# A change to a kernel

A Trainium2 kernel in raw Bass. Each change is traced through the code before it is run; then its result is given, and at the end why.

## The inputs

From the reference program:

~~~python
kernel_name = 'mk_flamingo_gated_d4_seqx_r4_73cd3e'
~~~

The reference program's inputs, by name, type and shape:

~~~text
x: float32 [16, 128, 256]
ctx_1024: float32 [16, 128, 256]
mask_BxSxS2_ik1: int32 [16, 128, 128]
g_xattn: float32 [4]
g_ffn: float32 [4]
L0_ffn_norm1_w: float32 [256]
L0_ffn_Wq: float32 [256, 256]
L0_ffn_Wk: float32 [256, 64]
L0_ffn_Wv: float32 [256, 64]
L0_ffn_Wo: float32 [256, 256]
L0_ffn_norm2_w: float32 [256]
L0_ffn_router_w: float32 [256, 8]
L0_ffn_router_b: float32 [8]
L0_ffn_W1: float32 [8, 256, 1024]
L0_ffn_b1: float32 [8, 1024]
L0_ffn_W2: float32 [8, 256, 1024]
L0_ffn_b2: float32 [8, 1024]
L0_ffn_W3: float32 [8, 1024, 256]
L0_ffn_b3: float32 [8, 256]
L1_xattn_Wq: float32 [256, 256]
L1_xattn_bq: float32 [256]
L1_xattn_Wk: float32 [256, 256]
L1_xattn_bk: float32 [256]
L1_xattn_Wv: float32 [256, 256]
L1_xattn_bv: float32 [256]
L1_xattn_Wo: float32 [256, 256]
L1_xattn_bo: float32 [256]
L1_ffn_sg_w: float32 [512, 256]
L1_ffn_su_w: float32 [512, 256]
L1_ffn_sd_w: float32 [256, 512]
L1_ffn_router_w: float32 [8, 256]
L1_ffn_routing_bias: float32 [8]
L1_ffn_wg: float32 [8, 512, 256]
L1_ffn_wu: float32 [8, 512, 256]
L1_ffn_wd: float32 [8, 256, 512]
L2_xattn_w_sim: float32 [768]
L2_xattn_b_sim: float32 [1]
L2_xattn_W_qv: float32 [1024, 256]
L2_xattn_b_qv: float32 [256]
L2_ffn_clip_x: float32 [1]
L2_ffn_clip_down: float32 [1]
L2_ffn_w_gate: float32 [704, 256]
L2_ffn_w_up: float32 [704, 256]
L2_ffn_w_down: float32 [256, 704]
L3_xattn_gamma: float32 [256]
L3_xattn_beta: float32 [256]
L3_ffn_Wg: float32 [4, 256]
L3_ffn_bg: float32 [4]
L3_ffn_Wi: float32 [1024, 256]
L3_ffn_Wo: float32 [256, 1024]
L3_ffn_A: float32 [4, 4, 256]
L3_ffn_B: float32 [4, 1024, 4]
~~~

## The kernel

This version passes the check below. Parts that the changes do not touch are left out, as marked.

~~~python
from contextlib import ExitStack
import numpy as np
import concourse.bass as bass
from concourse import mybir
ALU = mybir.AluOpType
ACT = mybir.ActivationFunctionType
AX = mybir.AxisListType.X
F32 = mybir.dt.float32
BF16 = mybir.dt.bfloat16
F32R = mybir.dt.float32r
I32 = mybir.dt.int32
U32 = mybir.dt.uint32
B, S, D = 16, 128, 256
P = 128
KD = D // P
T = B * S
NH, DH = 16, 16
# ... lines 18 to 23 left out
BANK = 512
NB = 8
ROUND = 12582912.0
SLOTS = 256
ROUTED = (2 * T + 8 * (SLOTS - 1)) // SLOTS
# ... lines 29 to 48 left out
    def __init__(self, eng, sem):
        self.eng, self.sem, self.n = eng, sem, 0
    def step(self, ins):
        ins.then_inc(self.sem, 1)
        self.n += 1
    def wait(self):
        self.eng.wait_ge(self.sem, self.n)
def build(nc, I, out):
# ... lines 57 to 59 left out
    def sb_in(ctx, name, shape, dt=F32):
        return ctx.enter_context(nc.sbuf_tensor(name, shape, dt))
# ... lines 62 to 71 left out
    with top:
        X = sb_in(top, "X", [P, B, D])
        Z = sb_in(top, "Z", [P, B, D])
        CONST = sb_in(top, "CONST", [P, C_END])
        IDB = sb_in(top, "IDB", [P, P], BF16)
        GATES = sb_in(top, "GATES", [P, 8])
        STATS = sb_in(top, "STATS", [P, B, 6])
        MV = sb_in(top, "MV", [P, B, 2])
        RSTD = sb_in(top, "RSTD", [P, B])
        SMALL = sb_in(top, "SMALL", [P, 4, B])
        PS = top.enter_context(nc.psum_tensor("PS", [P, NB, BANK], F32))
        TOKENS = nc.dram_tensor("rows_by_token", (T, D), F32, kind="Internal").ap()
        YT = nc.dram_tensor("results_by_choice", (2 * T + ROUTED * SLOTS, D), F32, kind="Internal").ap()
        ZT = None
# ... lines 86 to 89 left out
        IDENT = CONST[:, C_IDENT:C_IDENT + P]
# ... lines 91 to 94 left out
        CTX = sb_in(context, "CTX", [P, B, D])
        CTXT = sb_in(context, "CTXT", [P, KD, T])
        def stats(b, src):
            return nc.vector.bn_stats(STATS[:, b, :], src[:, b, :])
# ... lines 99 to 101 left out
            s_xs, s_gate = sem("x_stats"), sem("gates_done")
# ... lines 103 to 114 left out
                def _(act):
                    act.wait_ge(s_const, 48)
                    nc.scalar.activation(GATES[:, :], GATES[:, :], ACT.Tanh).then_inc(s_gate, 1)
# ... lines 118 to 130 left out
        def pair_target(dst, i):
            return dst[:, :, 2 * i * S:(2 * i + 2) * S].rearrange("p k (b s) -> p k b s", b=2)
# ... lines 133 to 138 left out
        def layernorm(tag, rms=False, src=None, have_stats=False, turned=False, loads=()):
            src = X if src is None else src
            s_stats, s_var, s_sd, s_ok, s_zd, s_za, s_tr, s_td, s_ta, s_ld = (
                sem(f"{tag}_{n}") for n in ("stats", "var", "sd", "rstd", "z_dve", "z_act", "turned",
                                            "zt_dve", "zt_act", "loaded"))
# ... lines 144 to 212 left out
                    def deviation(h):
                        act.wait_ge(s_var, h + 1)
                        nc.scalar.activation(SMALL[:, 1, half(h)], SMALL[:, 0, half(h)], ACT.Sqrt).then_inc(s_sd, 1)
# ... lines 216 to 238 left out
            s_tr, s_even, s_odd, s_ld = (sem(f"{tag}_{n}") for n in ("turned", "out_dve", "out_act", "loaded"))
# ... lines 240 to 249 left out
                def _(pe):
                    for i in range(pairs):
                        turn_pair(i, src, ident).then_inc(s_tr, 1)
                @block.vector
                def _(dve):
                    for i in range(0, pairs, 2):
                        dve.wait_ge(s_tr, i + 1)
                        nc.vector.tensor_copy(pair_target(dst, i), pair_bank(i, src.dtype)).then_inc(s_even, 1)
                @block.scalar
                def _(act):
                    for i in range(1, pairs, 2):
                        act.wait_ge(s_tr, i + 1)
                        nc.scalar.copy(pair_target(dst, i), pair_bank(i, src.dtype)).then_inc(s_odd, 1)
        def project(tag, W, sources, jobs_of, ones=None, loads=(), combine=None):
# ... lines 264 to 304 left out
                def _(act):
                    run = empties(act, "act", s_act)
                    for n in range(BLOCKS):
                        run(n)
# ... lines 309 to 320 left out
                def _(pool):
                    if ones is not None:
                        nc.gpsimd.memset(ones, 1.0).then_inc(s_one, 1)
        def cols_job(src, at, dst, c, n, bias=None):
# ... lines 325 to 330 left out
        def values_job(src, at, V, heads, n, r, bias=None):
# ... lines 332 to 358 left out
                        def x_stats(j):
                            dve.wait_ge(s_x, j + 1)
                            for b in (2 * j, 2 * j + 1):
                                stats(b, X).then_inc(s_st, 1)
# ... lines 363 to 503 left out
        def l0_attention():
            layernorm("l0a_ln", rms=True, have_stats=True)
            with ExitStack() as c:
                new_zt(c)
                AO = sb_in(c, "l0a_AO", [P, B, D])
                with ExitStack() as c2:
# ... lines 510 to 512 left out
                    with ExitStack() as c3:
                        W = sb_in(c3, "l0a_W", [P, KD, 2 * D + NG * DH])
                        XR = AO
                        with ExitStack() as c4:
# ... lines 517 to 523 left out
                            with nc.Block() as block:
# ... lines 525 to 534 left out
                                HB = B // 2
# ... lines 536 to 601 left out
                    def add_h(j, bank):
                        return nc.vector.tensor_tensor(Z[:, j, :], bank[:, 0:D], Z[:, j, :], ALU.add)
# ... lines 604 to 607 left out
        def rows_out(tag, W, srcT, empty, then, K=KD):
# ... lines 609 to 621 left out
                def _(dve):
                    for j in range(B):
                        dve.wait_ge(s_full, j + 1)
                        empty(j, PS[:, j % NB, :]).then_inc(s_empty, 1)
# ... lines 626 to 631 left out
                        then(j).then_inc(s_then, 1)
# ... lines 633 to 674 stand in the diff
                        if b >= NB:
                            pe.wait_ge(s_x, b - NB + 1)
                        for n, (t, k) in enumerate(feats):
                            ins = nc.tensor.matmul(PS[:, b % NB, 0:D], t[:, k, b * S:(b + 1) * S], W[:, n, :],
                                                   start=(n == 0), stop=(n == len(feats) - 1))
                        ins.then_inc(s_full, 1)
                @block.gpsimd
                def _(pool):
                    pool.wait_ge(s_gb, 1)
                    for b in range(B):
                        nc.gpsimd.tensor_tensor(X[:, b, :], X[:, b, :], BIAS, ALU.add).then_inc(s_xb, 1)
                @block.vector
                def _(dve):
                    def x_stats(b):
                        dve.wait_ge(s_x, b + 1)
                        stats(b, X).then_inc(s_st, 1)
# ... lines 691 to 700 left out
        def top_two(s_chain_name, c, dve, SRC, M8, IX, IXF, OH, experts):
# ... lines 702 to 710 left out
            for k in range(2):
                c.step(nc.vector.tensor_tensor(
# ... lines 713 to 719 stand in the diff
                M8 = sb_in(c, f"{tag}_M8", [P, B, 8])
# ... lines 721 to 745 left out
                s_log, s_dve, s_sel, s_rank, s_logit, s_gate, s_iota, s_a, s_rows, s_oa, s_ob, s_op, s_oc, s_tab = (
# ... lines 747 to 752 stand in the diff
                logits = PS[:, 0, 0:B * E8].rearrange("p (b e) -> p b e", e=E8)
                rank = PS[:, 1, 0:B * E8].rearrange("p (b e) -> p b e", e=E8)
                sums = PS[:, 2, 0:B * E8].rearrange("p (b e) -> p b e", e=E8)
                with nc.Block() as block:
                    @block.tensor
                    def _(pe):
                        for b in range(B):
                            for k in range(KD):
# ... lines 761 to 770 stand in the diff
                                pe.wait_ge(s_op, n // QN + 1)
# ... lines 772 to 781 stand in the diff
                        nc.gpsimd.iota(IOTA_T[:, :], pattern=[[1, expert_tiles]], base=0, channel_multiplier=0,
# ... lines 783 to 790 left out
                        for q in range(4):
                            pool.wait_ge(s_oa, q + 1)
                            nc.gpsimd.tensor_tensor(
                                OV[:, quarter(q), 1, :], OA[:, quarter(q), :],
                                CODE[:, quarter(q)].rearrange("p (n o) -> p n o", o=1).broadcast_to([P, QN, CH]),
# ... lines 796 to 810 stand in the diff
                        dve.wait_ge(s_log, 1)
# ... lines 812 to 881 left out
                        c.step(nc.vector.tensor_reduce(TEF[:, :], CMP[:, :, :], AX, ALU.add))
                        c.step(nc.vector.tensor_tensor(
# ... lines 884 to 890 stand in the diff
                        for k in range(2):
# ... lines 892 to 927 left out
            def __init__(self, c, tag):
                self.TOKEN = sb_in(c, f"{tag}_TOKEN", [P, self.CHUNKS], U32)
                self.CHOICE = sb_in(c, f"{tag}_CHOICE", [P, self.CHUNKS], U32)
        class ExpertWeights:
# ... lines 932 to 951 left out
            def first_tiles(self, sp):
                for j in range(2):
                    e = self.expert(sp, 0, j)
                    self.up(sp, e, j)
# ... lines 956 to 962 stand in the diff
            R = SLOTS // P
            RING = 4
            tiles = ROUTED
# ... lines 966 to 969 left out
            with ExitStack() as c:
                UH = sb_in(c, f"{tag}_UH", [P, RING, KD, 2, P], F32R)
                UL = sb_in(c, f"{tag}_UL", [P, RING, KD, 2, P], F32R)
                DH = sb_in(c, f"{tag}_DH", [P, RING, D], F32R)
                DL = sb_in(c, f"{tag}_DL", [P, RING, D], F32R)
# ... lines 975 to 990 stand in the diff
                 s_ycopy) = (sem(f"{tag}_{n}") for n in (
                     "up_high", "up_low", "down_high", "down_low", "turned", "cols_high", "cols_low", "up_done",
# ... lines 993 to 1012 left out
                with nc.Block() as block:
                    @block.sync
                    def _(sp):
# ... lines 1016 to 1028 left out
                        def down_bias(i, j):
                            e = weights.expert(sp, i, j)
                            if begun(i, j, 2):
# ... lines 1032 to 1037 stand in the diff
                    @block.tensor
                    def _(pe):
# ... lines 1040 to 1081 left out
                        def tile(i, j):
                            for f in range(NF):
                                up(i, j, f)
                                if begun(i, j, 1):
# ... lines 1086 to 1091 stand in the diff
                            down(*LAST, f)
                    @block.scalar
                    def _(act):
# ... lines 1095 to 1124 left out
                        def cols_high(i, j):
                            act.wait_ge(s_turn, 2 * i + j + 1)
                            nc.scalar.copy(CH[:, j % 2, :, :], cols_v(tb(j))).then_inc(s_ch, 1)
                        def tile(i, j):
                            for f in range(NF):
# ... lines 1130 to 1132 left out
                                if chunk_begun(i, j, f, 1):
                                    hidden_high(i, j, f - 1)
# ... lines 1135 to 1142 stand in the diff
                        for f in range(2, NF):
                            down_high(*LAST, f)
                    @block.vector
                    def _(dve):
# ... lines 1147 to 1193 left out
                        def tile(i, j):
                            for f in range(NF):
# ... lines 1196 to 1201 left out
                                if f == NF // 2 and exists(i, j + 1):
# ... lines 1203 to 1208 stand in the diff
                        out_rows(*BEFORE_LAST)
# ... lines 1210 to 1257 left out
        class Combine:
            RING = 8
# ... lines 1260 to 1270 left out
            def x_stats(self, dve, b):
                dve.wait_ge(self.s_used, 2 * b + 2)
                stats(b, X).then_inc(self.s_st, 1)
# ... lines 1274 to 1284 left out
            def end(self, dve):
                self.x_stats(dve, B - 1)
        def l0_moe():
# ... lines 1288 to 1293 stand in the diff
                                        (I["l0_b12"], I["l0_b3_rows"]))
                with ExitStack() as c2:
                    new_zt(c2)
                    XN = sb_in(c2, "l0m_XN", [P, B, D])
# ... lines 1298 to 1305 stand in the diff
                            sp.dma_start(N2[:, :], I["norm2_rows"]).then_inc(s_w, 16)
# ... lines 1307 to 1313 stand in the diff
                            nc.scalar.activation(SMALL[:, 2, :], SMALL[:, 1, :], ACT.Sqrt).then_inc(s_sd, 1)
                            for i in range(B // 2):
                                act.wait_ge(s_tr, i + 1)
                                nc.scalar.copy(pair_target(ZT, i), pair_bank(i, F32)).then_inc(s_zt, 1)
                        @block.tensor
                        def _(pe):
                            for i in range(B // 2):
                                pe.wait_ge(s_n, 2 * i + 2)
                                turn_pair(i, XN, IDENT).then_inc(s_tr, 1)
                        @block.vector
                        def _(dve):
                            nc.vector.tensor_scalar(SMALL[:, 1, :], SMALL[:, 0, :], 1.0 / D, RMS_EPS,
                                                    ALU.mult, ALU.add).then_inc(s_st, 1)
                            dve.wait_ge(s_sd, 1)
                            nc.vector.reciprocal(SMALL[:, 3, :], SMALL[:, 2, :]).then_inc(s_st, 1)
                            dve.wait_ge(s_st, 2)
                            dve.wait_ge(s_w, 48)
                            for b in range(B):
# ... lines 1332 to 1351 stand in the diff
                TAB = SlotTables(c, "l1m")
                TE = sb_in(c, "l1m_TE", [P, ROUTED], I32)
                new_zt(c)
                shared = SharedExpert(c, "l1m_sh", 512, 5)
                with ExitStack() as c1:
                    weights = ExpertWeights(c1, "l1m_e", 512, I["l1_up"], I["l1_down"], TE, None)
                    with ExitStack() as c2:
                        RW = sb_in(c2, "l1m_RW", [P, KD, 8])
                        RB = sb_in(c2, "l1m_RB", [P, 8])
                        SU = sb_in(c2, "l1m_SU", [P, KD, 2, 512])
                        SD = sb_in(c2, "l1m_SD", [P, 4, D])
                        layernorm("l1m_ln", have_stats=True, turned=True, loads=[
# ... lines 1364 to 1371 stand in the diff
        class SharedExpert:
            def __init__(self, c, tag, FF, gate):
                self.FF, self.gate = FF, gate
                self.UH, self.UL = (sb_in(c, f"{tag}_U{n}", [P, KD, 2, FF], F32R) for n in "HL")
                self.DH, self.DL = (sb_in(c, f"{tag}_D{n}", [P, FF // P, D], F32R) for n in "HL")
            def run(self, tag, lo, hi, split=None, on_sp=None, combine=None):
                UH, UL, DH, DL = self.UH, self.UL, self.DH, self.DL
                NF, TOK = self.FF // P, 256
# ... lines 1380 to 1398 left out
                        def _(sp):
                            if on_sp is not None:
                                on_sp(sp)
# ... lines 1402 to 1518 left out
        def rows_softmax(tag, QT, extra_col, E, NMAX, mask=None, scale=1.0):
# ... lines 1520 to 1587 left out
                def _(dve):
                    copies(dve, 0, nc.vector.tensor_copy)
                @block.scalar
                def _(act):
                    copies(act, 1, nc.scalar.copy)
# ... lines 1593 to 1779 left out
                        def deviation(n, lo, hi):
                            act.wait_ge(s_var, n)
                            nc.scalar.activation(SMALL[:, 1, lo:hi], SMALL[:, 0, lo:hi], ACT.Sqrt).then_inc(s_sd, 1)
# ... lines 1783 to 1837 left out
                        def normalise(b):
                            nc.vector.tensor_scalar(Z[:, b, :], X[:, b, :], MV[:, b, 0:1], RSTD[:, b:b + 1],
                                                    ALU.subtract, ALU.mult).then_inc(s_zd, 1)
                        def columns(b):
                            dve.wait_ge(s_tr, b + 1)
                            nc.vector.tensor_copy(ZT[:, :, tok(b)], zbank(b)).then_inc(s_zt, 1)
# ... lines 1844 to 1878 left out
                        def x_stats(b):
                            dve.wait_ge(s_x, b + 1)
                            stats(b, X).then_inc(s_xst, 1)
# ... lines 1882 to 1937 left out
                def _(pool):
                    nc.gpsimd.partition_all_reduce(OUT[:, 2:3], PM, P, bass.bass_isa.ReduceOp.max).then_inc(s_ar, 1)
# ... lines 1940 to 1977 left out
                        def _(pool):
                            nc.gpsimd.memset(ONES[:, :], 1.0).then_inc(s_one, 1)
                            nc.gpsimd.memset(RND[:, :], ROUND).then_inc(s_one, 1)
                        @block.scalar
                        def _(act):
                            nc.scalar.activation(CL[:, :], CL[:, :], ACT.Exp, scale=-1.0).then_inc(s_cl, 1)
# ... lines 1984 to 2225 left out
                        def deviation(n, lo, hi):
                            act.wait_ge(s_var, n)
                            nc.scalar.activation(SMALL[:, 1, lo:hi], SMALL[:, 0, lo:hi], ACT.Sqrt).then_inc(s_sd, 1)
# ... lines 2229 to 2232 left out
                        def columns(b):
                            act.wait_ge(s_tr, b + 1)
                            nc.scalar.copy(ZT[:, :, tok(b)], zbank(b)).then_inc(s_zta, 1)
# ... lines 2236 to 2273 left out
                        def normalise(b):
                            nc.vector.tensor_scalar(Z[:, b, :], X[:, b, :], MV[:, b, 0:1], RSTD[:, b:b + 1],
                                                    ALU.subtract, ALU.mult).then_inc(s_zd, 1)
# ... lines 2277 to 2281 left out
                        def columns(b):
                            dve.wait_ge(s_tr, b + 1)
                            nc.vector.tensor_copy(ZT[:, :, tok(b)], zbank(b)).then_inc(s_ztd, 1)
# ... lines 2285 to 2299 left out
                        def x_stats(b):
                            dve.wait_ge(s_x, b + 1)
                            stats(b, X).then_inc(s_xst, 1)
# ... lines 2303 to 2334 left out
        def l3_ffn():
            FF, E4, RK = 1024, 4, 4
            NF = FF // P
            NBK, R = T // BANK, BANK // P
            FIRST = R
            RING, HELD = 6, 4
            RS = 2 * 32 + E4 * RK
            NG3 = E4 + E4 * RK
            with ExitStack() as c:
# ... lines 2344 to 2365 left out
                ONES = sb_in(c, "l3f_ONES", [P, P])
# ... lines 2367 to 2373 stand in the diff
                names_ = ("small_loaded", "wi_loaded", "wo_loaded", "steps", "x_stats", "var", "sd", "rstd", "z_dve", "z_act",
                          "turned", "zt_dve", "zt_act", "low", "logits", "exp", "zeroed", "chosen", "weights_high", "bm_high",
# ... lines 2376 to 2378 left out
                (s_ld, s_wi, s_wo, s_st, s_xs, s_var, s_sd, s_ok, s_zd, s_za, s_tr, s_ztd, s_zta, s_l, s_lg, s_ex, s_one, s_lo,
                 s_wh, s_bh, s_wl, s_bl, s_dg, s_pc, s_cp, s_ch, s_cl, s_p1, s_p2, s_h1, s_h2, s_h, s_hh, s_hl, s_o, s_x,
                 s_gw, s_out, s_rt) = (sem(f"l3f_{n}") for n in names_)
# ... lines 2382 to 2393 left out
                with nc.Block() as block:
# ... lines 2395 to 2407 left out
                    def _(pe):
# ... lines 2409 to 2440 left out
                        def first(u):
                            n, f = units[u]
# ... lines 2443 to 2449 stand in the diff
                            for p, (w, x, k) in enumerate(passes):
# ... lines 2451 to 2504 left out
                    def _(act):
                        def deviation(n, lo, hi):
                            act.wait_ge(s_var, n)
                            nc.scalar.activation(SMALL[:, 1, lo:hi], SMALL[:, 0, lo:hi], ACT.Sqrt).then_inc(s_sd, 1)
# ... lines 2509 to 2512 left out
                        def columns(i):
                            act.wait_ge(s_tr, i + 1)
                            nc.scalar.copy(pair_target(ZT, i), turn_bank(i)).then_inc(s_zta, 1)
# ... lines 2516 to 2518 left out
                        def cols_high(n):
# ... lines 2520 to 2523 left out
                            nc.scalar.copy(CH[:, n % 2, :, :], ZT[:, :, n * BANK:(n + 1) * BANK]).then_inc(s_ch, 1)
                        def copy_piece(q):
                            n, what = q // 3, q % 3
                            act.wait_ge(s_pc, q + 1)
                            cols = slice(n * BANK, (n + 1) * BANK)
# ... lines 2529 to 2536 stand in the diff
                            if u >= HELD:
                                act.wait_ge(s_h, u - HELD + 1)
                            nc.scalar.activation(HA(u), PS[:, u % 4, :], ACT.Relu).then_inc(s_h1, 1)
                        def hidden_high(u):
# ... lines 2541 to 2543 left out
                            nc.scalar.copy(HH[:, u % RING, :], HR(u)).then_inc(s_hh, 1)
# ... lines 2545 to 2611 left out
                        def normalise(b):
                            nc.vector.tensor_scalar(Z[:, b, :], X[:, b, :], MV[:, b, 0:1], RSTD[:, b:b + 1],
                                                    ALU.subtract, ALU.mult).then_inc(s_zd, 1)
                        def columns(i):
                            dve.wait_ge(s_tr, i + 1)
                            nc.vector.tensor_copy(pair_target(ZT, i), turn_bank(i)).then_inc(s_ztd, 1)
# ... lines 2618 to 2751 left out
        for n, steps in enumerate(layers):
# ... lines 2753 to 2758 left out
def kernel(**inputs):
# ... lines 2760 to 2764 left out
    rows = lambda v: _np.ascontiguousarray(_np.broadcast_to(v.reshape(1, -1), (P, v.size)))
    cols = lambda v: v.reshape(-1, P).T
    arrays = {
# ... lines 2768 to 2775 left out
        "wk_rep": _np.repeat(a["L0_ffn_Wk"].reshape(D, NG, 1, DH), NH // NG, axis=2).reshape(D, D),
# ... lines 2777 to 2783 stand in the diff
        e, _, _, ff = w.shape
        return w.reshape(e, KD, P, 2, ff).transpose(0, 2, 1, 3, 4)
    def down(w):
        e, ff, _ = w.shape
# ... lines 2788 to 2832 left out
~~~

## The check

Each version is built for the chip and then run in the instruction-level simulator with its race detector on. The run must end, and the outputs must be finite and agree with the reference within bounds. A version can fail by a data race, a semaphore race, a deadlock, NaN or inf, wrong values, a read of memory that it has not written, or a refusal by the build. The simulator fills memory that was never written with NaN and refuses most reads of bytes that still belong to an earlier tile.

## Change 1, to the kernel above

~~~diff
--- before.py
+++ after.py
@@ -633,42 +633,190 @@
         carried = ExitStack()
         l1 = {}
         def l1_tiles():
-            for name, shape in (("V", [P, B, NH, DH + 1]), ("KT", [P, KD, T]),
-                                ("BC", [P, 2, KD]),
-                                ("BR", [P, 2, D])):
+            for name, shape in (("V", [P, B, NH, DH + 1]), ("BC", [P, 2, KD]), ("WKV", [P, KD, 2 * D])):
                 l1[name] = sb_in(carried, f"l1a_{name}", shape)
-        def l1_keys_values(combine):
+            l1["KT"] = CTX.rearrange("p b d -> p (b d)").rearrange("p (k t) -> p k t", k=KD)
+        class KeysValues:
+            UNITS = ([("k", 0), ("v", 0), ("k", 1), ("k", 2), ("k", 3), ("k", 4), ("v", 1), ("v", 2), ("v", 3),
+                      ("k", 5), ("k", 6), ("k", 7)] + [("v", b) for b in range(4, B)])
+            LOGITS, RANKS, TABLE, EXPERTS, BEHIND = (0, 2), (2, 6), (6, 9), (9, 16), 16
+            def __init__(self, tag, lo, hi):
+                self.lo, self.hi = lo, hi
+                self.s_full, self.s_out = sem(f"{tag}_full"), sem(f"{tag}_out")
+            def bank(self, u):
+                return PS[:, 4 + u % 4, :]
+            def pe(self, pe, lo, hi):
+                for u in range(lo, hi):
+                    what, n = self.UNITS[u]
+                    if u - self.lo >= 4:
+                        pe.wait_ge(self.s_out, u - self.lo - 3)
+                    for k in range(KD):
+                        if what == "k":
+                            block, c = n // KD, n % KD
+                            ins = nc.tensor.matmul(self.bank(u), l1["WKV"][:, k, c * P:(c + 1) * P],
+                                                   CTXT[:, k, block * BANK:(block + 1) * BANK],
+                                                   start=(k == 0), stop=(k == KD - 1))
+                        else:
+                            ins = nc.tensor.matmul(self.bank(u)[:, 0:D], CTXT[:, k, n * S:(n + 1) * S],
+                                                   l1["WKV"][:, k, D:2 * D], start=(k == 0), stop=(k == KD - 1))
+                    ins.then_inc(self.s_full, 1)
+            def act(self, act, lo, hi):
+                for u in range(lo, hi):
+                    what, n = self.UNITS[u]
+                    act.wait_ge(self.s_full, u - self.lo + 1)
+                    if what == "k":
+                        block, c = n // KD, n % KD
+                        ins = nc.scalar.activation(l1["KT"][:, c, block * BANK:(block + 1) * BANK], self.bank(u),
+                                                   ACT.Identity, bias=l1["BC"][:, 1, c:c + 1])
+                    else:
+                        ins = nc.scalar.copy(l1["V"][:, n, :, 0:DH],
+                                             self.bank(u)[:, 0:D].rearrange("p (h e) -> p h e", e=DH))
+                    ins.then_inc(self.s_out, 1)
+            def end(self, eng):
+                eng.wait_ge(self.s_out, self.hi - self.lo)
+        def l1_queries(QT, WO, BO):
+            GR, GB = 4, 4
             with ExitStack() as c:
-                W = sb_in(c, "l1a_WKV", [P, KD, 2 * D])
-                project("l1a_kv", W[:, :, :], [CTXT], lambda n: (
-                    [cols_job(0, 0, l1["KT"], k, n, l1["BC"][:, 1, :]) for k in range(KD)]
-                    + [values_job(0, D, l1["V"], NH, n, r, l1["BR"][:, 0, :]) for r in range(BANK // S)]),
-                    ones=l1["V"][:, :, :, DH], combine=combine,
-                    loads=[(W[:, :, i * D:(i + 1) * D], I[f"l1_w{w}_t"].rearrange("(k p) n -> p k n", p=P))
-                           for i, w in enumerate("kv")]
-                    + [(l1["BC"][:, :, :], I["l1_bias_cols"]), (l1["BR"][:, :, :], I["l1_bias_rows"])])
+                GA = sb_in(c, "l1a_GA", [P, B, 2, D])
+                WQ = sb_in(c, "l1a_WQ", [P, KD, D])
+                BV = sb_in(c, "l1a_BV", [P, KD, P])
+                W12 = l1["W12"]
+                kv = KeysValues("l1a_kv2", KeysValues.BEHIND, len(KeysValues.UNITS))
+                s_g = [sem(f"l1q_results{i}") for i in range(B // 2)]
+                s_w, s_c1, s_c2, s_xst, s_st, s_var, s_sd, s_ok, s_z, s_tr, s_zt, s_q, s_qt, s_bv, s_bo = (
+                    sem(f"l1q_{n}") for n in ("w", "first_added", "second_added", "x_stats", "steps", "var", "sd", "rstd",
+                                              "z", "turned", "zt", "queries", "queries_out", "bias_product", "bias"))
+                qb = lambda k: PS[:, 4 + k, :]
+                with nc.Block() as block:
+                    @block.sync
+                    def _(sp):
+                        by_block = YT[0:2 * T, :].rearrange("(k b p) d -> p b k d", k=2, p=P)
+                        for i in range(B // 2):
+                            for b in range(2 * i, 2 * i + 2):
+                                sp.dma_start(GA[:, b, :, :], by_block[:, b, :, :]).then_inc(s_g[i], 16)
+                            if i == 1:
+                                for tile, array in ((WQ[:, :, :], I["l1_wq_t"].rearrange("(k p) n -> p k n", p=P)),
+                                                    (WO[:, :, :], I["l1_wo_t"].rearrange("(k p) n -> p k n", p=P)),
+                                                    (BV[:, :, :], I["l1_bv_cols"]), (BO[:, :], I["l1_bo_rows"])):
+                                    sp.dma_start(tile, array).then_inc(s_w, 16)
+                    @block.vector
+                    def _(dve):
+                        ch = Chain(dve, s_st)
+                        def add(b, k):
+                            if k == 0:
+                                dve.wait_ge(s_g[b // 2], 32)
+                            else:
+                                dve.wait_ge(s_c1, b + 1)
+                            nc.vector.scalar_tensor_tensor(out=X[:, b, :], in0=GA[:, b, k, :], scalar=W12[:, k, b:b + 1],
+                                                           in1=X[:, b, :], op0=ALU.mult,
+                                                           op1=ALU.add).then_inc(s_c2 if k else s_c1, 1)
+                        def x_stats(b):
+                            dve.wait_ge(s_c2, b + 1)
+                            stats(b, X).then_inc(s_xst, 1)
+                        def scales(g):
+                            dve.wait_ge(s_xst, GB * (g + 1))
+                            row_scales(ch, s_var, GB * g, GB * (g + 1))
+                        def factors(g):
+                            row_factors(dve, ch, s_sd, g + 1, s_ok, GB * g, GB * (g + 1))
+                        for i in range(B // 2):
+                            for b in (2 * i, 2 * i + 1):
+                                add(b, 0)
+                            if i >= 1:
+                                for b in (2 * i - 2, 2 * i - 1):
+                                    x_stats(b)
+                            if i >= 2 and i % 2 == 0:
+                                scales(i // 2 - 1)
+                            for b in (2 * i, 2 * i + 1):
+                                add(b, 1)
+                            if i >= 2 and i % 2 == 0:
+                                factors(i // 2 - 1)
+                        for b in (B - 2, B - 1):
+                            x_stats(b)
+                        scales(GR - 1)
+                        factors(GR - 1)
+                        dve.wait_ge(s_bv, 1)
+                        dve.wait_ge(s_w, 64)
+                        nc.vector.tensor_tensor(BO[:, :], PS[:, 6, 0:D], BO[:, :], ALU.add).then_inc(s_bo, 1)
+                    @block.scalar
+                    def _(act):
+                        def deviation(g):
+                            act.wait_ge(s_var, g + 1)
+                            part = slice(GB * g, GB * (g + 1))
+                            nc.scalar.activation(SMALL[:, 1, part], SMALL[:, 0, part], ACT.Sqrt).then_inc(s_sd, 1)
+                        def normalise(g):
+                            act.wait_ge(s_ok, g + 1)
+                            for b in range(GB * g, GB * (g + 1)):
+                                nc.scalar.activation(Z[:, b, :], X[:, b, :], ACT.Identity, bias=SMALL[:, 2, b:b + 1],
+                                                     scale=RSTD[:, b:b + 1]).then_inc(s_z, 1)
+                        def columns(g):
+                            for i in (2 * g, 2 * g + 1):
+                                act.wait_ge(s_tr, i + 1)
+                                nc.scalar.copy(pair_target(ZT, i), pair_bank(i % 4, F32)).then_inc(s_zt, 1)
+                        def queries(g):
+                            for k in range(KD):
+                                act.wait_ge(s_q, KD * g + k + 1)
+                                nc.scalar.activation(QT[:, k, g * BANK:(g + 1) * BANK], qb(k), ACT.Identity,
+                                                     bias=l1["BC"][:, 0, k:k + 1]).then_inc(s_qt, 1)
+                        kv.act(act, kv.lo, kv.hi)
+                        for g in range(GR):
+                            deviation(g)
+                            normalise(g)
+                            if g >= 1:
+                                queries(g - 1)
+                            columns(g)
+                        queries(GR - 1)
+                    @block.tensor
+                    def _(pe):
+                        kv.pe(pe, kv.lo, kv.hi)
+                        kv.end(pe)
+                        for g in range(GR):
+                            for i in (2 * g, 2 * g + 1):
+                                pe.wait_ge(s_z, 2 * i + 2)
+                                if i >= 4:
+                                    pe.wait_ge(s_zt, i - 3)
+                                for k in range(KD):
+                                    for j in range(2):
+                                        ins = nc.tensor.transpose(pair_bank(i % 4, F32)[:, k, j, :],
+                                                                  Z[:, 2 * i + j, k * P:(k + 1) * P], IDENT)
+                                ins.then_inc(s_tr, 1)
+                            pe.wait_ge(s_zt, 2 * g + 2)
+                            if g == 0:
+                                pe.wait_ge(s_w, 64)
+                            for k in range(KD):
+                                if g >= 1:
+                                    pe.wait_ge(s_qt, KD * (g - 1) + k + 1)
+                                for j in range(KD):
+                                    ins = nc.tensor.matmul(qb(k), WQ[:, j, k * P:(k + 1) * P],
+                                                           ZT[:, j, g * BANK:(g + 1) * BANK],
+                                                           start=(j == 0), stop=(j == KD - 1))
+                                ins.then_inc(s_q, 1)
+                        for k in range(KD):
+                            ins = nc.tensor.matmul(PS[:, 6, 0:D], BV[:, k, :], WO[:, k, :],
+                                                   start=(k == 0), stop=(k == KD - 1))
+                        ins.then_inc(s_bv, 1)
         def l1_attention():
             with ExitStack() as c:
                 new_zt(c)
                 WO = sb_in(c, "l1a_WO", [P, KD, D])
+                BO = sb_in(c, "l1a_BO", [P, D])
                 AO = Z
                 with ExitStack() as c2:
                     QT = sb_in(c2, "l1a_QT", [P, KD, T])
-                    with ExitStack() as c3:
-                        W = sb_in(c3, "l1a_WQ", [P, KD, D])
-                        layernorm("l1a_ln", have_stats=True, turned=True, loads=[
-                            (W[:, :, :], I["l1_wq_t"].rearrange("(k p) n -> p k n", p=P)),
-                            (WO[:, :, :], I["l1_wo_t"].rearrange("(k p) n -> p k n", p=P))])
-                        project("l1a_q", W[:, :, :], [ZT], lambda n: (
-                            [cols_job(0, 0, QT, k, n, l1["BC"][:, 0, :]) for k in range(KD)]))
+                    l1_queries(QT, WO, BO)
                     attention_core("l1a", QT, l1["KT"], l1["V"], AO, NH, causal=False)
                 transpose_all("l1a_ao", AO, ZT)
-                add_product("l1a_o", [(ZT, k) for k in range(KD)], WO, l1["BR"][:, 1, :], 1)
+                add_product("l1a_o", [(ZT, k) for k in range(KD)], WO, BO[:, :], 1,
+                            reload=(CTX[:, :, :], I["ctx_1024"].rearrange("b s d -> s b d")))
             carried.close()
-        def add_product(tag, feats, W, BIAS, gate):
+        def add_product(tag, feats, W, BIAS, gate, reload):
             s_full, s_x, s_gb, s_xb, s_st = (sem(f"{tag}_{n}") for n in ("out", "out_added", "gated_bias",
                                                                          "bias_added", "stats"))
+            s_re = sem(f"{tag}_reloaded")
             with nc.Block() as block:
+                @block.sync
+                def _(sp):
+                    sp.dma_start(*reload).then_inc(s_re, 16)
+                    sp.wait_ge(s_re, 16)
                 @block.tensor
                 def _(pe):
                     for b in range(B):
@@ -713,7 +861,7 @@
                     OH[:, k, :, :], iota,
                     IXF[:, :, k:k + 1].broadcast_to([P, B, experts]), ALU.is_equal))
             c.wait()
-        def route(tag, RW, bias_rows, gating, gate, W12, ROWS, TAB, TE, expert_tiles):
+        def route(tag, RW, bias_rows, gating, gate, W12, ROWS, TAB, TE, expert_tiles, weights, fill=None):
             E8 = 8
             with ExitStack() as c:
                 L = sb_in(c, f"{tag}_L", [P, B, E8])
@@ -747,6 +895,7 @@
                     sem(f"{tag}_{n}") for n in ("logits", "steps", "chosen", "ranks", "biased", "gate", "iota", "exp",
                                                 "rows_stored", "block_onehot", "place_onehot", "row_parts",
                                                 "block_parts", "table"))
+                s_te = sem(f"{tag}_experts")
                 QN = 2 * B // 4
                 quarter = lambda q: slice(q * QN, (q + 1) * QN)
                 table = PS[:, 3, 0:2 * CH]
@@ -761,10 +910,14 @@
                                 ins = nc.tensor.matmul(logits[:, b, :], ZT[:, k, b * S:(b + 1) * S], RW[:, k, :],
                                                        start=(k == 0), stop=(k == KD - 1), skip_group_check=True)
                         ins.then_inc(s_log, 1)
+                        if fill is not None:
+                            fill.pe(pe, *fill.LOGITS)
                         pe.wait_ge(s_sel, 1)
                         nc.tensor.matmul(rank, CONST[:, C_LESS:C_LESS + P], A[:, :, :],
                                          start=True, stop=True).then_inc(s_rank, 1)
                         nc.tensor.matmul(sums, ONES[:, :], A[:, :, :], start=True, stop=True).then_inc(s_rank, 1)
+                        if fill is not None:
+                            fill.pe(pe, *fill.RANKS)
                         for n in range(2 * B):
                             if n % QN == 0:
                                 pe.wait_ge(s_ob, n // QN + 1)
@@ -772,10 +925,14 @@
                                 pe.wait_ge(s_oc, n // QN + 1)
                             ins = nc.tensor.matmul(table, OB[:, n, :], OV[:, n, :, :],
                                                    start=(n == 0), stop=(n == 2 * B - 1))
+                            if fill is not None and n % QN == QN - 1 and n < 2 * B - 1:
+                                fill.pe(pe, fill.TABLE[0] + n // QN, fill.TABLE[0] + n // QN + 1)
                         ins.then_inc(s_tab, 1)
                     @block.sync
                     def _(sp):
                         sp.dma_start(TOKENS.rearrange("(b p) d -> p b d", p=P), ROWS[:, :, :]).then_inc(s_rows, 16)
+                        sp.wait_ge(s_te, 1)
+                        weights.first_tiles(sp)
                         sp.wait_ge(s_rows, 16)
                     @block.gpsimd
                     def _(pool):
@@ -796,15 +953,21 @@
                                 ALU.mult).then_inc(s_oc, 1)
                     @block.scalar
                     def _(act):
+                        if fill is not None:
+                            fill.act(act, *fill.LOGITS)
                         act.wait_ge(s_logit, 1)
                         if gating == "softmax":
                             nc.scalar.activation(G[:, 0, :], G[:, 0, :], ACT.Exp).then_inc(s_a, 1)
                         else:
                             nc.scalar.activation(L[:, :, :], L[:, :, :], ACT.Exp, scale=-1.0).then_inc(s_a, 1)
+                        if fill is not None:
+                            fill.act(act, *fill.RANKS)
                         act.wait_ge(s_iota, 7)
                         for q in range(4):
                             act.wait_ge(s_oa, q + 1)
                             nc.scalar.mul(OV[:, quarter(q), 0, :], OA[:, quarter(q), :], PART[:, 0:1]).then_inc(s_op, 1)
+                        if fill is not None:
+                            fill.act(act, *fill.TABLE)
                     @block.vector
                     def _(dve):
                         c = Chain(dve, s_dve)
@@ -884,7 +1047,7 @@
                             SUMS[:, at, :, :], SUMS[:, 1 - at, :, :],
                             ST[:, 0, :].rearrange("p (o e) -> p o e", o=1).broadcast_to([P, B, E8]), ALU.add))
                         c.wait()
-                        c.step(nc.vector.tensor_copy(TE[:, 0:expert_tiles], TEF[:, :]))
+                        nc.vector.tensor_copy(TE[:, 0:expert_tiles], TEF[:, :]).then_inc(s_te, 1)
                         for k in range(2):
                             c.step(nc.vector.tensor_tensor(SL[:, k, :, :], OH[:, k, :, :], SUMS[:, at, :, :], ALU.mult))
                         c.wait()
@@ -956,7 +1119,7 @@
                     if self.bias:
                         self.up_bias(sp, e, j)
                     self.down(sp, e, j)
-        def expert_tiles(tag, weights, TAB):
+        def expert_tiles(tag, weights, TAB, fill=None, on_dve=None, place=None, s_place=None):
             FF, bias, U, DN = weights.FF, weights.bias, weights.U, weights.DN
             s_up, s_down = weights.s_up, weights.s_down
             NF = FF // P
@@ -975,16 +1138,19 @@
                 ROW = sb_in(c, f"{tag}_ROW", [P, 2, R, D])
                 CH = sb_in(c, f"{tag}_CH", [P, 2, KD, SLOTS], F32R)
                 CL = sb_in(c, f"{tag}_CL", [P, 2, KD, SLOTS], F32R)
-                SG = sb_in(c, f"{tag}_SG", [P, RING, SLOTS])
-                HR = sb_in(c, f"{tag}_HR", [P, RING, SLOTS])
+                if place is None:
+                    place = sb_in(c, f"{tag}_place", [P, 2 * RING * SLOTS + 2 * R * D + 2 * D])
+                at = [0, RING * SLOTS, 2 * RING * SLOTS, 2 * RING * SLOTS + 2 * R * D, 2 * RING * SLOTS + 2 * R * D + 2 * D]
+                SG = place[:, at[0]:at[1]].rearrange("p (f s) -> p f s", f=RING)
+                HR = place[:, at[1]:at[2]].rearrange("p (f s) -> p f s", f=RING)
+                Y = place[:, at[2]:at[3]].rearrange("p (j r d) -> p j r d", j=2, r=R)
                 HH = sb_in(c, f"{tag}_HH", [P, 2, NF, SLOTS], F32R)
                 HL = sb_in(c, f"{tag}_HL", [P, 2, NF, SLOTS], F32R)
-                Y = sb_in(c, f"{tag}_Y", [P, 2, R, D])
                 AT = sb_in(c, f"{tag}_AT", [P, 2, 2, R], U32)
                 s_from, s_to = sem(f"{tag}_gather_from"), sem(f"{tag}_put_to")
                 if bias:
                     BU = weights.BU
-                    BD = sb_in(c, f"{tag}_BD", [P, 2, D])
+                    BD = place[:, at[3]:at[4]].rearrange("p (j d) -> p j d", j=2)
                 s_bias, s_row, s_store = ([sem(f"{tag}_{n}{par}") for par in range(2)]
                                           for n in ("down_bias", "rows_loaded", "stored"))
                 (s_uh, s_ul, s_dh, s_dl, s_turn, s_ch, s_cl, s_up_done, s_silu, s_hr, s_hh, s_hl, s_y,
@@ -1032,6 +1198,8 @@
                                 sp.wait_ge(s_ycopy, 2 * i + j - 1)
                             sp.dma_start(BD[:, j % 2, :], bias[1][bass.ds(e, 1), :, :]
                                          .rearrange("o p d -> (o p) d")).then_inc(s_bias[j % 2], 16)
+                        if s_place is not None:
+                            sp.wait_ge(s_place, 1)
                         turns(sp, load)
                         if bias:
                             down_bias(*LAST)
@@ -1086,6 +1254,9 @@
                                     down(i, j - 1, f)
                                 if f == NF // 2 and exists(i, j + 1):
                                     turn(i, j + 1)
+                        if fill is not None:
+                            fill.pe(pe, *fill.EXPERTS)
+                            fill.end(pe)
                         turn(0, 0)
                         turns(pe, tile)
                         for f in range(NF):
@@ -1135,8 +1306,12 @@
                                 silu(i, j, f)
                                 if f == NF // 2 and exists(i, j + 1):
                                     cols_high(i, j + 1)
+                        if fill is not None:
+                            fill.act(act, *fill.EXPERTS)
                         up_high(0, 0, 0)
                         up_high(0, 0, 1)
+                        if s_place is not None:
+                            act.wait_ge(s_place, 1)
                         cols_high(0, 0)
                         turns(act, tile)
                         hidden_high(*LAST, NF - 1)
@@ -1203,6 +1378,8 @@
                                     cols_low(i, j + 1)
                         up_low(0, 0, 0)
                         up_low(0, 0, 1)
+                        if on_dve is not None:
+                            on_dve(dve)
                         cols_low(0, 0)
                         turns(dve, tile)
                         hidden_low(*LAST, NF - 1)
@@ -1288,6 +1465,9 @@
             c = carried
             W12 = sb_in(c, "l0m_W12", [P, 2, B])
             TAB = SlotTables(c, "l0m")
+            l1_tiles()
+            l1["W12"] = W12
+            kv = KeysValues("l1a_kv", 0, KeysValues.BEHIND)
             with ExitStack() as c1:
                 TE = sb_in(c1, "l0m_TE", [P, ROUTED], I32)
                 weights = ExpertWeights(c1, "l0m_e", 1024, I["l0_up"], I["l0_down"], TE,
@@ -1298,8 +1478,8 @@
                     N2 = sb_in(c2, "l0m_N2", [P, D])
                     RW = sb_in(c2, "l0m_RW", [P, KD, 8])
                     RB = sb_in(c2, "l0m_RB", [P, 8])
-                    s_w, s_st, s_sd, s_n, s_tr, s_zt = (
-                        sem(f"l0m_{n}") for n in ("w", "steps", "sd", "normed", "turned", "zt"))
+                    s_w, s_st, s_sd, s_n, s_tr, s_zt, s_one = (
+                        sem(f"l0m_{n}") for n in ("w", "steps", "sd", "normed", "turned", "zt", "ones"))
                     with nc.Block() as block:
                         @block.sync
                         def _(sp):
@@ -1307,7 +1487,14 @@
                             sp.dma_start(RB[:, :], I["l0_rb_rows"]).then_inc(s_w, 16)
                             sp.dma_start(RW[:, :, :],
                                          I["L0_ffn_router_w"].rearrange("(k p) n -> p k n", p=P)).then_inc(s_w, 16)
-                            sp.wait_ge(s_w, 48)
+                            for i, w in enumerate("kv"):
+                                sp.dma_start(l1["WKV"][:, :, i * D:(i + 1) * D],
+                                             I[f"l1_w{w}_t"].rearrange("(k p) n -> p k n", p=P)).then_inc(s_w, 16)
+                            sp.dma_start(l1["BC"][:, :, :], I["l1_bias_cols"]).then_inc(s_w, 16)
+                            sp.wait_ge(s_w, 96)
+                        @block.gpsimd
+                        def _(pool):
+                            nc.gpsimd.memset(l1["V"][:, :, :, DH], 1.0).then_inc(s_one, 1)
                         @block.scalar
                         def _(act):
                             act.wait_ge(s_st, 1)
@@ -1332,20 +1519,13 @@
                                 nc.vector.scalar_tensor_tensor(out=XN[:, b, :], in0=Z[:, b, :],
                                                                scalar=SMALL[:, 3, b:b + 1], in1=N2[:, :],
                                                                op0=ALU.mult, op1=ALU.mult).then_inc(s_n, 1)
-                    route("l0m_r", RW, RB[:, :], "softmax", 4, W12, XN, TAB, TE, ROUTED)
-                    s_xh = sem("l0m_x_h")
-                    with nc.Block() as block:
-                        @block.sync
-                        def _(sp):
-                            weights.first_tiles(sp)
-                        @block.vector
-                        def _(dve):
-                            nc.vector.scalar_tensor_tensor(out=X[:, :, :], in0=Z[:, :, :], scalar=GATES[:, 4:5],
-                                                           in1=X[:, :, :], op0=ALU.mult, op1=ALU.add).then_inc(s_xh, 1)
-                expert_tiles("l0m_e", weights, TAB)
-            l1_tiles()
-            with ExitStack() as c1:
-                l1_keys_values(Combine(c1, "l0m_c", W12))
+                    route("l0m_r", RW, RB[:, :], "softmax", 4, W12, XN, TAB, TE, ROUTED, weights, kv)
+                s_xh = sem("l0m_x_h")
+                def add_h(dve):
+                    nc.vector.scalar_tensor_tensor(out=X[:, :, :], in0=Z[:, :, :], scalar=GATES[:, 4:5],
+                                                   in1=X[:, :, :], op0=ALU.mult, op1=ALU.add).then_inc(s_xh, 1)
+                    dve.wait_ge(s_xh, 1)
+                expert_tiles("l0m_e", weights, TAB, kv, add_h, Z.rearrange("p b d -> p (b d)"), s_xh)
         def l1_moe():
             with ExitStack() as c:
                 W12 = sb_in(c, "l1m_W12", [P, 2, B])
@@ -1364,8 +1544,8 @@
                             (RB[:, :], I["l1_rb_rows"]),
                             (RW[:, :, :], I["l1_rw_t"].rearrange("(k p) n -> p k n", p=P)),
                             (SU[:, :, :, :], I["l1_shared_up"]), (SD[:, :, :], I["l1_shared_down"])])
-                        route("l1m_r", RW, RB[:, :], "sigmoid", 5, W12, Z, TAB, TE, ROUTED)
-                        shared.run("l1m_sh1", 0, B // 2, split=(SU, SD), on_sp=weights.first_tiles)
+                        route("l1m_r", RW, RB[:, :], "sigmoid", 5, W12, Z, TAB, TE, ROUTED, weights)
+                        shared.run("l1m_sh1", 0, B // 2, split=(SU, SD))
                     expert_tiles("l1m_e", weights, TAB)
                 combine = Combine(c, "l1m_c", W12)
                 shared.run("l1m_sh2", B // 2, B, on_sp=combine.load, combine=combine)
@@ -2367,7 +2547,7 @@
                 CH, CL = (sb_in(c, f"l3f_C{n}", [P, 2, KD, BANK], F32R) for n in "HL")
                 HH, HL = (sb_in(c, f"l3f_H{n}", [P, RING, BANK], F32R) for n in "HL")
                 HA = lambda u: WI.rearrange("p k f -> p (k f)")[:, (u % HELD) * BANK:(u % HELD + 1) * BANK]
-                WB = WO.rearrange("p n d -> p (n d)")
+                WB = sb_in(c, "l3f_WB", [P, T])
                 zrow = Z.rearrange("p b d -> p (b d)")
                 HB = lambda u: zrow[:, (u % HELD) * BANK:(u % HELD + 1) * BANK]
                 HR = lambda u: zrow[:, (HELD + u % HELD) * BANK:(HELD + u % HELD + 1) * BANK]
@@ -2443,7 +2623,9 @@
                             if f == 0:
                                 pe.wait_ge(s_ch, n + 1)
                                 pe.wait_ge(s_cl, n + 1)
-                                pe.wait_ge(s_cp, 3 * (n + 1))
+                                pe.wait_ge(s_cp, 3 * n + 2)
+                            if u == 2:
+                                pe.wait_ge(s_cp, 3)
                             if u >= 4:
                                 pe.wait_ge(s_h2, u - 3)
                             passes = [(w, x, k) for k in range(KD) for w, x in ((WIH, CH), (WIH, CL), (WIL, CH))]
@@ -2529,8 +2711,6 @@
                             if what < 2:
                                 nc.scalar.copy(LT[:, what, cols], PS[0:RS, piece_bank(q), :]).then_inc(s_cp, 1)
                             else:
-                                if n == 0:
-                                    act.wait_ge(s_wl, 2)
                                 nc.scalar.copy(WB[:, cols], PS[:, piece_bank(q), :]).then_inc(s_cp, 1)
                         def read(u):
                             act.wait_ge(s_p1, u + 1)
@@ -2777,7 +2957,8 @@
         "L0_ffn_Wv": a["L0_ffn_Wv"],
         "L0_ffn_Wo": a["L0_ffn_Wo"],
         "l1_bias_cols": _np.stack([cols(a["L1_xattn_bq"]), cols(a["L1_xattn_bk"])], axis=1),
-        "l1_bias_rows": _np.stack([rows(a["L1_xattn_bv"]), rows(a["L1_xattn_bo"])], axis=1),
+        "l1_bv_cols": _np.repeat(cols(a["L1_xattn_bv"])[:, :, None], P, axis=2),
+        "l1_bo_rows": rows(a["L1_xattn_bo"]),
     }
     def up(w1, w2):
         w = _np.stack([w1, w2], axis=2)
~~~

### Trace

1. The hunks in order.
   - 633: `l1_tiles` keeps V, BC and a new WKV, and KT becomes a view of CTX. `KeysValues` (banks 4-7, `s_full`/`s_out`) and `l1_queries` (GA, WQ, BV, banks 0-6, `s_g[0..7]`, `s_w`) are new. `add_product` gains `reload` into CTX.
   - 713-796: `route` takes `weights` and `fill`, with fill units between its matmuls, `s_te`, and `first_tiles` on SP.
   - 884: the TE write signals `s_te` and leaves the chain.
   - 956-1203: `expert_tiles` takes `fill`, `on_dve`, `place` and `s_place`. SG, HR, Y and BD become slices of `place`.
   - 1288-1364: l0m creates the l1 tiles, loads WKV and BC on `s_w` (SP waits 96), memsets V's ones column, and passes `add_h`, Z and `s_xh`. l1m moves `first_tiles` into `route`.
   - 2367-2529: WB becomes its own tile, `s_cp` waits become finer, a `s_wl` wait goes.
   - 2777: two host arrays replace `l1_bias_rows`.

2. KT view. CTX holds B·D = 16·256 = 4096 floats, and KD·T = 2·2048 = 4096, so the shapes agree. Keys are made from CTXT, not CTX, so overwriting CTX does not disturb the source. The reload writes CTX in `add_product`, whose block follows `attention_core`. SP waits 16 on `s_re`, which has that one DMA. The initial CTX load is left out. This closes on printed lines.

3. KeysValues units. The list has 12 entries plus v4..v15, 24 in all. Keys 0..7 give `block = n // 2`, 0..3, and `c = n % 2`. The first object runs 0..15, the second 16..23. Reuse of a bank at u waits `u - lo - 3`: u=4 waits 1, u=15 waits 12, and u=23 in the second object waits 4. Each is the copy of the unit four earlier, the same bank. A k unit is 512 fp32, exactly one bank.

4. Can fill deadlock `route`? PE issues units 0, 1 before `s_sel`. ACT copies them before the Exp and gives `s_out` 2. PE then issues 2..5, and units 4 and 5 wait 1 and 2, already met. ACT's copies of 2..5 come after its Exp, so the vector engine is not starved of `s_a`. Units 6, 7, 8 go after n = 7, 15, 23 and wait 3, 4, 5, which ACT's RANKS copies supply before its `s_op` steps. ACT's TABLE copies come after all four `s_op`. Banks 4-7 are apart from logits, rank, sums and table in 0-3, so an open table group in bank 3 is undisturbed. In `expert_tiles` units 9..15 wait 6..12, and `fill.end` waits 16, the number of copies. No cycle.

5. TE and first tiles. SP waits `s_te` 1, and the only increment is the TE copy. The chain loses both the step and its count, so later `c.wait()` values agree. `first_tiles` needs weights allocated earlier, and both callers construct `weights` before `route`.

6. `place`. Offsets are 0, 1024, 2048, 3072, 3584, all within Z's 4096. Does anything write Z before `add_h` has read it? SP waits `s_place` before `turns(sp, load)`, ACT waits it before `cols_high(0, 0)`, and the vector engine waits `s_xh` inside `add_h`. PE writes no SBUF. The visible users of SG, HR, Y and BD follow those waits, and `up_high`/`up_low` write the weight rings, which are not in Z.

7. The l0m opening block. SP issues N2, RB, RW, then WKV's k half, v half, and BC, each `.then_inc(s_w, 16)`. That is six DMAs, 96 at the end, and SP waits 96. The vector block still has `dve.wait_ge(s_w, 48)` before the loop that reads `in1=N2[:, :]`. Before the change only three DMAs used `s_w`, so 48 meant all had landed. Can 48 now be reached with N2 missing? SP issues all six with no wait between them. The Trainium skill's DMA page says that the semaphore counts up to 16 engine completions per DMA, that completion is not FIFO per issuing engine, and that a count for one DMA can be filled by another in flight on the same semaphore. So 48 may be partial counts of several, while bytes of N2 have not landed. SP's wait for 96 does not gate the vector engine in this block.

8. Does some other wait order N2 for the vector engine? Its preceding waits are `s_sd` 1, from ACT's Sqrt, which waits only `s_st` 1, and `s_st` 2, its own steps. None comes from a DMA. The suspicion stands: a wait that different increments can meet, with N2 read behind it. Other new code gives each pair of loads its own semaphore, `s_g[i]`, and waits the full 32, and waits the full 64 on its own `s_w`. This one wait has an intermediate value.

9. Readers of the other new loads. WKV and BC are first read in `route`, after the block that holds SP's wait of 96. V's ones column is written by GpSimd in that same earlier block. These are covered.

10. `l1_queries`, vector side. `add(b, 0)` waits 32 on its pair, both DMAs. `add(b, 1)` waits `s_c1` b+1 and `x_stats` waits `s_c2` b+1. At i=2, stats 0..3 exist for `scales(0)`; at i=6, stats up to 11 for `scales(2)`; the tail handles 12..15. ACT's `deviation(1)` follows `columns(0)`, which needs only group 0, so `factors(1)` is served. `row_scales` and `row_factors` are left out.

11. `l1_queries`, PE side. `kv.end(pe)` waits 8 before banks 4, 5 become query banks. Group g waits `s_zt` 2g+2 and `s_qt` 2(g-1)+k+1. ACT runs `queries(g-1)` before `columns(g)`, so no cycle forms. Bank 6 gets the bias product, read after `s_bv`. BV repeats bv over 128 columns, so the product is bv·WO on every row. With the softmax weights adding to one, moving bv behind the attention is equivalent.

12. The l3 hunks. WB adds 8 KiB, whose total depends on tiles left out. `piece_bank` and the units' order are left out, so the `s_cp` waits cannot be settled. The l0m phase grows by V and WKV and loses four expert tiles; its total also rests on `ExpertWeights` shapes that are left out.

13. Weighing. Orders, banks and counts close except one: `dve.wait_ge(s_w, 48)`, which now stands over 96 of increments in flight. It is met early in layer 0's MoE and is visible statically on every schedule as an ambiguous wait. The access to N2 behind it could also be named a data race, but the cause is the shared semaphore count. The forecast is a semaphore race, with a space refusal as the lesser possibility.

Verdict before the run: it fails with a semaphore race (chance of passing: 10 in 100).

### Result

The version failed with a semaphore race.

~~~text
SemaphoreRace: DVE (I-2268) waits for semaphore $152 l0m_w >= 48, which can be met by SP (I-2189) (incremented it to 16), SP (I-2190) (incremented it to 32), SP (I-2191) (incremented it to 48) and also by SP (I-2192) (incremented it to 64), SP (I-2193) (incremented it to 80), SP (I-2194) (incremented it to 96): on hardware the wait may pass after either.
~~~

## Trying a fix

Steps 7 and 8 found it: "DVE (I-2268)" is `dve.wait_ge(s_w, 48)`. SP's first three increments on `l0m_w`, to 48, are N2, RB and RW; those to 64, 80 and 96 are WKV twice and BC. The wait must require all six increments.

~~~diff
--- before.py
+++ after.py
@@ -1515,5 +1515,5 @@
                             nc.vector.reciprocal(SMALL[:, 3, :], SMALL[:, 2, :]).then_inc(s_st, 1)
                             dve.wait_ge(s_st, 2)
-                            dve.wait_ge(s_w, 48)
+                            dve.wait_ge(s_w, 96)
                             for b in range(B):
                                 nc.vector.scalar_tensor_tensor(out=XN[:, b, :], in0=Z[:, b, :],
~~~

Six DMAs give 6 x 16 = 96, so no increment is left outside the wait and N2 has landed before it is read. SP issues all six without a wait, so no deadlock or extra space comes with the edit. The printed `s_g` and `l1q_w` waits already count their full totals. The remaining risk is a hidden second fault: the finer `s_cp` waits in `l3_ffn`, which rest on left-out lines. Chance of passing: 70 in 100.

The patched version passed the check.

The pass confirms that the wait for 96 ends the ambiguity and that no second fault was hidden from this check; the patched version was not run on a chip. It cures the fault with more order than needed: the `N2` loop now waits for `WKV` and `BC` too, giving up that overlap. "The wait must require all six increments" is false: with the last three on a semaphore of their own, 48 would do.

## Why change 1 failed

The rule that decides the case, for loads in flight that the waiting engine has not waited for before: a wait on their semaphore is unambiguous only if every increment that it does not count is ordered after the wait or after the increments that it counts. The message reports a breach of it: SP issues the last three loads with no wait, so their increments are ordered after neither. The Trainium skill's DMA page agrees, as step 7 tells. Before the change the old count was the full total of the three loads on the semaphore, which protected the read.

On a chip the vector engine could read `N2` before it has landed, so harm is possible there (not run).

The trace in hindsight. The forecast was right. Step 7 decided it, and step 8 showed that no other wait orders `N2`. Step 8's sentence about the other new code holds too: each pair of `GA` loads has its own `s_g[i]` with a wait for the full 32, and the four loads of `WQ`, `WO`, `BV` and `BO` share the one `s_w` of `l1_queries` with waits for the full 64. The other recounted numbers hold: 24 units, `place` ending at 3584 of 4096, `kv.end` at 16 and 8. The patched version's pass clears, for this check, the trace's doubts about space (steps 12 and 13) and the l3 `s_cp` waits (step 12), which rested on left-out lines; so did step 10's `row_scales` and `row_factors` and what step 6 says of `up_high` and `up_low`. Step 4's "already met" goes too far: no printed line makes ACT's copies of units 0 and 1 finish before PE reaches units 4 and 5. Those copies come first in ACT's block and wait only for `s_full`, so the waits do end and the step's "No cycle" is not touched. Step 2's "This closes on printed lines" goes too far, since the lines that load `CTX` and the body of `attention_core` are left out.

To carry over. When a change adds DMAs to a semaphore that already has waiters, recount the total and check every older wait on it, on every engine: where the loads can be in flight together, a kept wait below the new total no longer says which of them have landed.
